# A change to a kernel

A Trainium2 kernel in raw Bass. Each change is traced through the code before it is run; then its result is given, and at the end why.

## The inputs

From the reference program:

~~~python
kernel_name = 'mk_conv_seq_d1_conv_nchw512_abba49'
_drawn_inputs = setup_inputs
def setup_inputs(seed: int = 0):
    np.random.seed(seed)
    _w = jnp.asarray
    def _rec_inputs():
        import jax
        import jax.numpy as jnp
        _gk = jax.random.key(seed)
        x = 7.22e-05 + 1 * jax.random.normal(jax.random.fold_in(_gk, 1), (16, 512, 32, 32), jnp.float32)
        return x
    x = _rec_inputs()
    def _L0_conv_setup():
        import jax, jax.numpy as jnp
        import numpy as np
        import math
        B, C, H, W = (16, 512, 32, 32)
        GROUPS = 32
        EPS = 1e-05
        def group_norm(x, w, b):
            Bx, Cx, Hx, Wx = x.shape
            xg = x.reshape(Bx, GROUPS, Cx // GROUPS, Hx, Wx)
            mean = xg.mean(axis=(2, 3, 4), keepdims=True)
            var = xg.var(axis=(2, 3, 4), keepdims=True)
            xg = (xg - mean) * jax.lax.rsqrt(var + EPS)
            xn = xg.reshape(Bx, Cx, Hx, Wx)
            return xn * w[None, :, None, None] + b[None, :, None, None]
        key = jax.random.key(seed)
        ks = jax.random.split(key, 4)
        x = jax.random.normal(ks[0], (B, C, H, W), dtype=jnp.float32)
        gn_w = jnp.ones((C,), dtype=jnp.float32)
        gn_b = jnp.zeros((C,), dtype=jnp.float32)
        qkv_w = jax.random.normal(ks[1], (3 * C, C), dtype=jnp.float32) * (1.0 / math.sqrt(C))
        qkv_b = jnp.zeros((3 * C,), dtype=jnp.float32)
        out_w = jax.random.normal(ks[2], (C, C), dtype=jnp.float32) * (1.0 / math.sqrt(C))
        out_b = jnp.zeros((C,), dtype=jnp.float32)
        return {'x': x, 'gn_w': gn_w, 'gn_b': gn_b, 'qkv_w': qkv_w, 'qkv_b': qkv_b, 'out_w': out_w, 'out_b': out_b}
    _L0_conv_all = _L0_conv_setup()
    _L0_conv_in = {k: v for k, v in _L0_conv_all.items() if k in ('gn_w', 'gn_b', 'qkv_w', 'qkv_b', 'out_w', 'out_b', )}
    del _L0_conv_all
    return {
        "x": x,
        "L0_conv_gn_w": _L0_conv_in["gn_w"],
        "L0_conv_gn_b": _L0_conv_in["gn_b"],
        "L0_conv_qkv_w": _L0_conv_in["qkv_w"],
        "L0_conv_qkv_b": _L0_conv_in["qkv_b"],
        "L0_conv_out_w": _L0_conv_in["out_w"],
        "L0_conv_out_b": _L0_conv_in["out_b"],
    }
def setup_inputs(seed=0):
    import zlib
    import numpy as np
    out = dict(_drawn_inputs(seed))
    spreads = {'L0_conv_gn_w': (1.0, 0.6),
     'L0_conv_gn_b': (0.0, 0.1),
     'L0_conv_qkv_b': (0.0, 0.1),
     'L0_conv_out_b': (0.0, 0.1)}
    factors = {}
    for name, (base, spread) in spreads.items():
        noise = np.random.default_rng([zlib.crc32(name.encode()), seed]).standard_normal(out[name].shape)
        drawn = base * np.exp(spread * noise) if base else spread * noise
        out[name] = jnp.asarray(drawn.astype(out[name].dtype))
    for name, factor in factors.items():
        out[name] = (out[name] * factor).astype(out[name].dtype)
    return out
~~~

## The kernel

This version passes the check below. Parts that the changes do not touch are left out, as marked.

~~~python
from contextlib import ExitStack
import numpy as np
import concourse.bass as bass
from concourse import mybir
FP32 = mybir.dt.float32
FP32R = mybir.dt.float32r
ALU = mybir.AluOpType
ACT = mybir.ActivationFunctionType
AX = mybir.AxisListType
P = 128
B, C, H, W = 16, 512, 32, 32
N = H * W
GROUPS = 32
EPS = 1e-5
SCALE = 1.0 / float(C) ** 0.5
CT = C // P
MT = N // P
HALF = 512
NB = N // HALF
DMA = 16
T0, S0, V0, A0, UNITS = 0, 8, 36, 44, 52
T_ORDER = [(0, 1), (1, 1), (2, 1), (3, 1), (0, 0), (1, 0), (2, 0), (3, 0)]
A22, S1, A11, S2, S3, A12, S4 = range(7)
PRODUCTS = [(A11, "b11"), (A12, "b21"), (S1, "t1"), (S2, "t2"), (S3, "t3"), (A22, "t4"), (S4, "b22")]
P_A11, P_A12, P_S1, P_S2, P_S3, P_A22, P_S4 = range(7)
T_SUM = {S1: (1, 2), S2: (3, 5), S3: (4, 6), S4: (7, 8)}
BQ, BK, BV, GW, GB, BO = (CT * i for i in range(6))
def attention_kernel(nc, x, wq, wk, wv, wo_t, cols, block_avg, out):
    x_v = x.rearrange("b (k p) n -> b p k n", p=P)
    out_v = out.rearrange("b (k p) n -> b p k n", p=P)
    w_v = [[w.rearrange("(k p) n -> p k n", p=P) for w in pair] for pair in ((wk, wq), (wv, wo_t))]
    ctx = ExitStack()
    with ctx:
        def sb(name, shape, dt=FP32):
            return ctx.enter_context(nc.sbuf_tensor(name, shape, dt))
        def sem(name):
            return ctx.enter_context(nc.semaphore(name))
# ... lines 38 to 42 left out
        stage = sb("stage", [P, 16, HALF])
# ... lines 44 to 59 left out
        key_raw, keybias = sb("key_raw", [P, MT]), sb("keybias", [P, MT])
# ... lines 61 to 63 left out
        stats_d = nc.dram_tensor("stats_d", (C, NB * 6), FP32).ap()
        pair_d = nc.dram_tensor("pair_d", (C, 2), FP32).ap()
        sum_row, inv_row = (nc.dram_tensor(n, (NB, HALF), FP32).ap() for n in ("sum_row", "inv_row"))
        bias_row = nc.dram_tensor("bias_row", (1, N), FP32).ap()
        ring = ctx.enter_context(nc.psum_tensor("ring", [P, 8, HALF], FP32))
# ... lines 69 to 74 left out
        def h_pair(kb, half):
            at = 4 * kb + half
            return stage[:, at:at + 3:2, :]
        h_part_full = {n: stage[:, 8 + 2 * i:10 + 2 * i, :] for i, n in enumerate(("t1", "t2", "t3", "t4"))}
        t_full = {"a21": 4, S1: 6, S2: 12, S3: 8, S4: 10}
        def t_part(t, a, kk):
            return t[:, 8 + 2 * a + kk, :]
        def moving(t_h, t_r, name, kk):
            if name[0] == "t":
                return t_r[:, 2 * (int(name[1]) - 1) + kk, :]
            kb, half = int(name[1]) - 1, int(name[2]) - 1
            return t_h[:, 2 * kb + kk, half * HALF:(half + 1) * HALF]
        def v_part(t, m):
            return t[:, 8 + m, :]
        def p_tiles(t, nb, m, count=1):
            at = 16 * nb + m
            return t[:, at:at + count, :]
        def t_bank(b, j):
            return (j + 1) % 8 if b == 0 else j
        u_bank = [4, 5, 6, 0]
        s_col = sem("cols_loaded")
        s_avg = sem("avg_loaded")
        s_w = [[sem(f"weights{w}_loaded{k}") for k in range(CT)] for w in range(2)]
        s_x = [sem(f"x_loaded{k}") for k in range(CT)]
        s_ones, s_half, s_warm = sem("ones_set"), sem("minus_half_set"), sem("elementwise_ready")
# ... lines 100 to 107 left out
        s_prod_lo = [sem(f"product{w}_lo_done") for w in range(2)]
        s_bb, s_bqk = sem("bias_dot_step"), sem("bias_dot_done")
        s_vec, s_vec_sb = sem("weight_vector_done"), sem("weight_vectors_copied")
        s_unit = sem("unit_done")
# ... lines 112 to 121 left out
        s_bias_out, s_bias_in, s_kb = sem("key_bias_in_dram"), sem("key_bias_spread"), sem("keybias_done")
        s_a21 = sem("a21_copied")
        s_tsum, s_thi, s_tlo = sem("t_part_summed"), sem("t_part_hi_done"), sem("t_part_lo_done")
        s_p1, s_p2, s_p3 = sem("first_product_copied"), sem("second_sum_copied"), sem("third_sum_copied")
        s_c11, s_c12, s_c21, s_c22 = (sem(f"scores{q}_done") for q in ("11", "12", "21", "22"))
# ... lines 127 to 138 left out
        NORM, GSTEP = 8, 4
        def lone_wait(eng, which, count):
            eng.wait_ge(which, count)
            eng.sem_inc(s_carrier, 1)
# ... lines 143 to 156 left out
            def key_bias(b):
                sp.wait_ge(s_dotall, b + 1)
                sp.dma_start(bias_row[:, :], h_full[0:1, 1, :]).then_inc(s_bias_out, DMA)
                sp.wait_ge(s_bias_out, (b + 1) * DMA)
                if b > 0:
                    sp.wait_ge(s_kb, b)
                with nc.allow_non_contiguous_dma(reason="1024 numbers"):
                    sp.dma_start(key_raw[:, :], bias_row[0, :].rearrange("(m p) -> p m", p=P)).then_inc(s_bias_in, DMA)
            def group_stats(n):
                sp.wait_ge(s_stats, (n + 1) * CT * NB)
                sp.dma_start(stats_d.rearrange("(k p) e -> p k e", p=P),
                             stats[:, :, :, :].rearrange("p k s e -> p k (s e)")).then_inc(s_stats_out, DMA)
                sp.wait_ge(s_stats_out, n * DMA)
                sp.dma_start(of_group[:, :], stats_d.rearrange("(g q) e -> g (q e)", g=GROUPS)).then_inc(s_stats_in, DMA)
                sp.wait_ge(s_gstep, n * GSTEP)
                sp.dma_start(pair_d.rearrange("(g q) e -> g q e", g=GROUPS), group_pair[:, :, :]).then_inc(s_pair_out, DMA)
                sp.wait_ge(s_pair_out, n * DMA)
                sp.dma_start(pair[:, :, :], pair_d.rearrange("(k p) e -> p k e", p=P)).then_inc(s_pair_in, DMA)
            def own_sums(b, nb):
                sp.wait_ge(s_allsum, b * 2 + nb + 1)
                sp.dma_start(sum_row[nb:nb + 1, :], stage[0:1, 8 * nb + 1, :]).then_inc(s_sum_out, DMA)
                sp.wait_ge(s_sum_out, (b * 2 + nb + 1) * DMA)
                sp.dma_start(own_sum[:, :], sum_row[nb, :].rearrange("(p f) -> p f", p=P)).then_inc(s_sum_in, DMA)
            def spread_inverses(b, nb):
                sp.wait_ge(s_own, b * 2 + nb + 1)
                sp.dma_start(inv_row[nb, :].rearrange("(p f) -> p f", p=P), own_inv[:, :]).then_inc(s_inv_out, DMA)
                sp.wait_ge(s_inv_out, (b * 2 + nb + 1) * DMA)
                if b + nb > 0:
                    sp.wait_ge(s_scaled, b * 8 + nb * CT)
                sp.dma_start(inv[:, :], inv_row[nb:nb + 1, :].to_broadcast([P, HALF])).then_inc(s_inv, DMA)
# ... lines 187 to 207 left out
        def _(pe):
            def three(ps_out, st_hi, st_lo, m_hi, m_lo, first, last, goes_on=False):
                nc.tensor.matmul(ps_out, st_hi, m_hi, start=first, stop=False, skip_group_check=goes_on)
                nc.tensor.matmul(ps_out, st_hi, m_lo, start=False, stop=False, skip_group_check=goes_on)
                return nc.tensor.matmul(ps_out, st_lo, m_hi, start=False, stop=last, skip_group_check=goes_on)
            def weight_vector(v, dst):
                pe.wait_ge(s_rows_sum[v // 2], DMA)
                for i in range(CT):
                    a = nc.tensor.matmul(dst[:, i:i + 1], weighted[v][:, i * P:(i + 1) * P], ones[:, :],
                                         start=True, stop=True)
                a.then_inc(s_vec, 1)
            def product_step(w, k, banks, between=None):
                pe.wait_ge(s_wlo[w], k + 1)
                for i in range(CT):
                    cs = slice(i * P, (i + 1) * P)
                    if w == 1 and k == 0 and i == CT - 1:
                        pe.wait_ge(s_prod_lo[0], 1)
                    if i == 2 and between:
                        between()
                    a = three(ring[:, banks[i], :], w_hi[w][:, 2 * k, cs], w_lo[w][:, 2 * k, cs],
                              w_hi[w][:, 2 * k + 1, :], w_lo[w][:, 2 * k + 1, :], k == 0, k == CT - 1)
                    if k == CT - 1:
                        a.then_inc(s_prod[w], 1)
            def first_mean():
                pe.wait_ge(s_avg, DMA)
                pe.wait_ge(s_aggr, CT)
                nc.tensor.matmul(ps_mean, avg[:, :], mv[:, :, 0], start=True, stop=True).then_inc(s_mean, 1)
            def first_vectors():
                pe.wait_ge(s_norm, 5)
                pe.wait_ge(s_ones, 1)
                weight_vector(0, ps_kd)
                weight_vector(1, ps_tb)
# ... lines 240 to 244 left out
                product_step(1, k, u_bank, first_vectors if k == CT - 1 else None)
            def t_bank_free(b, j):
                if b > 0:
                    pe.wait_ge(s_scaled, (b - 1) * 8 + j + 1)
                elif j < 3:
                    pe.wait_ge(s_prod_lo[0], CT)
                elif j < 6:
                    pe.wait_ge(s_prod_lo[1], j - 2)
                elif j == 6:
                    pe.wait_ge(s_vec_sb, 3)
                else:
                    pe.wait_ge(s_prod_lo[1], CT)
            def t_bank_read(b, bank):
                j = [t_bank(b, j) for j in range(8)].index(bank)
                if j < 2:
                    pe.wait_ge(s_a21, b * 2 + j + 1)
                else:
                    pe.wait_ge(s_tsum, b * 8 + (1, 2, 4, 6, 7, 8)[j - 2])
            def t_units(b):
                for j, (i, half) in enumerate(T_ORDER):
# ... lines 265 to 270 left out
                    for k in range(CT):
                        if j == 0:
                            pe.wait_ge(s_hlo, b * CT + k + 1)
                        a = three(at, g_hi[:, k, cs], g_lo[:, k, cs], h_hi[:, k, here], h_lo[:, k, here],
                                  k == 0, k == CT - 1)
                    a.then_inc(s_unit, 1)
            def score_products(b):
                for p, (a, name) in enumerate(PRODUCTS):
                    own_bank = p in (P_A12, P_S1, P_S4)
                    for i in range(CT):
                        cs = slice(i * P, (i + 1) * P)
                        if i == 0:
                            pe.wait_ge(s_tlo, b * 14 + 2 * a + 2)
                            if name[0] == "t":
                                pe.wait_ge(s_hplo, b * 4 + int(name[1]))
                        if p in (P_A11, P_A12):
                            t_bank_read(b, 4 * own_bank + i)
                        elif p == P_S1:
                            pe.wait_ge(s_c11, b * 4 + i + 1)
                        elif p == P_S2:
                            pe.wait_ge(s_p1, b * 4 + i + 1)
                        elif p == P_S3:
                            pe.wait_ge(s_p2, b * 4 + i + 1)
# ... lines 294 to 299 left out
                        for kk in range(2):
                            m = three(at, t_part(r_hi, a, kk)[:, cs], t_part(r_lo, a, kk)[:, cs],
                                      moving(h_hi, r_hi, name, kk), moving(h_lo, r_lo, name, kk),
                                      opens and kk == 0, kk == 1, not opens)
                        m.then_inc(s_unit, 1)
            def v_units(b):
                for m in range(MT):
# ... lines 307 to 337 left out
        def _(act):
            def weight_part(w, k):
                act.wait_ge(s_w[w][k], 2 * DMA)
                nc.scalar.activation(w_hi[w][:, 2 * k:2 * k + 2, :], raw[w][:, 2 * k:2 * k + 2, :],
                                     ACT.Copy).then_inc(s_whi[w], 1)
            def product_part(w, i, dst, src):
                act.wait_ge(s_prod[w], i + 1)
                nc.scalar.activation(dst[:, i, :], src, ACT.Identity).then_inc(s_prod_hi[w], 1)
            def h_hi_part(k):
                nc.scalar.activation(h_hi[:, k, :], xs[:, k, :], ACT.Identity, bias=h_bias[:, k:k + 1],
                                     scale=h_scale[:, k:k + 1]).then_inc(s_hhi, 1)
            def h_full_part(k, done):
                nc.scalar.activation(h_full[:, k, :], xs[:, k, :], ACT.Identity, bias=h_bias[:, k:k + 1],
                                     scale=h_scale[:, k:k + 1]).then_inc(done, 1)
            def h_combined_part(b, c):
                act.wait_ge(s_hsum, b * 4 + c + 1)
                nc.scalar.activation(r_hi[:, 2 * c:2 * c + 2, :], stage[:, 8 + 2 * c:10 + 2 * c, :],
                                     ACT.Copy).then_inc(s_hphi, 1)
            def wq_wk_rows(k):
                act.wait_ge(s_wlo[0], k + 1)
                for side, bias in ((0, BQ), (1, BK)):
                    rows = raw[0][:, 2 * k + side, :]
                    nc.scalar.activation(rows, rows, ACT.Identity,
                                         scale=col[:, bias + k:bias + k + 1]).then_inc(s_rows[0], 1)
            def first_full(k):
                act.wait_ge(s_rows_sum[0], DMA)
                if k == CT - 1:
                    act.wait_ge(s_vec, 2)
                h_full_part(k, s_first[k])
# ... lines 367 to 389 left out
            for c in range(CT):
                h_combined_part(0, c)
            act.wait_ge(s_vec_sb, 2)
            def copy_a21(b, kk):
                act.wait_ge(s_unit, b * UNITS + T0 + kk + 1)
                if kk == 0:
                    act.wait_ge(s_dot, (b + 1) * CT)
                nc.scalar.activation(stage[:, t_full["a21"] + kk, :], ring[:, t_bank(b, kk), :], ACT.Identity,
                                     bias=t_bias[:, kk:kk + 1]).then_inc(s_a21, 1)
            def t_direct_part(b, a, kk):
                j = {A22: 2, A11: 4, A12: 6}[a] + kk
                i = T_ORDER[j][0]
                act.wait_ge(s_unit, b * UNITS + T0 + j + 1)
                nc.scalar.activation(t_part(r_hi, a, kk), ring[:, t_bank(b, j), :], ACT.Identity,
                                     bias=t_bias[:, i:i + 1]).then_inc(s_thi, 1)
            def t_sum_part(b, a, kk):
                act.wait_ge(s_tsum, b * 8 + T_SUM[a][kk])
                nc.scalar.activation(t_part(r_hi, a, kk), stage[:, t_full[a] + kk, :], ACT.Copy).then_inc(s_thi, 1)
            def copy_scores(b, p, i, m, to, done):
                act.wait_ge(s_unit, b * UNITS + S0 + 4 * p + i + 1)
                nc.scalar.activation(stage[:, to, :], ring[:, i, :], ACT.Identity,
                                     bias=keybias[:, m:m + 1]).then_inc(done, 1)
            def shift_input(b, k):
                if b == 0 and k == 0:
                    act.wait_ge(s_vec_sb, 3)
                nc.scalar.activation(xs[:, k, :], xs[:, k, :], ACT.Identity,
                                     bias=out_bias[:, k:k + 1]).then_inc(s_shifted, 1)
            def exponential(b, nb, q):
                act.wait_ge(s_sub, b * 8 + nb * CT + q + 1)
                here = stage[:, 8 * nb + 2 * q:8 * nb + 2 * q + 2, :]
                nc.scalar.activation(here, here, ACT.Exp, scale=SCALE).then_inc(s_exp, 1)
            def p_part(b, nb, q):
                act.wait_ge(s_exp, b * 8 + nb * CT + q + 1)
                if nb == 0 and q == 0:
                    act.wait_ge(s_unit, b * UNITS + V0)
                nc.scalar.activation(p_tiles(r_hi, nb, 2 * q, 2), stage[:, 8 * nb + 2 * q:8 * nb + 2 * q + 2, :],
                                     ACT.Copy).then_inc(s_phi, 1)
            def v_hi_part(b, m):
                act.wait_ge(s_unit, b * UNITS + V0 + m + 1)
                nc.scalar.activation(v_part(r_hi, m), ring[:, m, :], ACT.Identity).then_inc(s_vhi, 1)
            for b in range(B):
                copy_a21(b, 0)
                copy_a21(b, 1)
                for kk in range(2):
                    t_direct_part(b, A22, kk)
                for kk in range(2):
                    t_sum_part(b, S1, kk)
                for kk in range(2):
                    t_direct_part(b, A11, kk)
                for a in (S2, S3):
                    for kk in range(2):
                        t_sum_part(b, a, kk)
                for kk in range(2):
                    t_direct_part(b, A12, kk)
                for kk in range(2):
                    t_sum_part(b, S4, kk)
                act.wait_ge(s_kb, b + 1)
                for i in range(CT):
                    copy_scores(b, P_A11, i, i, i, s_p1)
                for k in range(CT):
                    shift_input(b, k)
                act.wait_ge(s_tlo, (b + 1) * 14)
                for i in range(CT):
                    copy_scores(b, P_S2, i, i, 8 + i, s_p2)
                for i in range(CT):
# ... lines 455 to 465 left out
                exponential(b, 0, 3)
                v_hi_part(b, 2)
                p_part(b, 0, 3)
                v_hi_part(b, 3)
                v_hi_part(b, 4)
                v_hi_part(b, 5)
                exponential(b, 1, 0)
                p_part(b, 1, 0)
                v_hi_part(b, 6)
                v_hi_part(b, 7)
                for q in range(1, CT):
                    exponential(b, 1, q)
                    p_part(b, 1, q)
                if b + 1 < B:
                    act.wait_ge(s_affine, (b + 1) * 3)
                    act.wait_ge(s_unit, b * UNITS + A0)
                    for k in range(CT):
                        if k == 0:
                            act.wait_ge(s_sum_out, (b * 2 + 1) * DMA)
                        h_full_part(k, s_hf)
                        h_hi_part(k)
                    for c in range(CT):
                        if c == 0:
                            act.wait_ge(s_unit, b * UNITS + A0 + CT)
                        h_combined_part(b + 1, c)
        @block.gpsimd
        def _(pool):
            nc.gpsimd.memset(minus_half[:, :], -0.5).then_inc(s_half, 1)
            pool.wait_ge(s_half, 1)
            nc.gpsimd.tensor_tensor(rstd[:, :], minus_half[:, :], minus_half[:, :], ALU.add).then_inc(s_warm, 1)
            def rows(w, k):
                return raw[0][:, 2 * k:2 * k + 2, :] if w == 0 else wo_rows[k][:, :]
            def add_rows(w):
                sides = 2 - w
                pool.wait_ge(s_rows[w], 2 * sides)
                nc.gpsimd.dma_start(rows(w, 2), rows(w, 0), accum_op=ALU.add).then_inc(s_even[w], DMA)
                pool.wait_ge(s_rows[w], 4 * sides)
                nc.gpsimd.dma_start(rows(w, 3), rows(w, 1), accum_op=ALU.add).then_inc(s_odd[w], DMA)
            def sum_rows(w):
                pool.wait_ge(s_even[w], DMA)
                pool.wait_ge(s_odd[w], DMA)
                nc.gpsimd.dma_start(rows(w, 3), rows(w, 2), accum_op=ALU.add).then_inc(s_rows_sum[w], DMA)
# ... lines 508 to 514 left out
            def key_dot_all(b):
                lone_wait(pool, s_dot, (b + 1) * CT)
                nc.gpsimd.partition_all_reduce(h_full[:, 1, :], h_full[:, 0, :], P,
                                               bass.bass_isa.ReduceOp.add).then_inc(s_dotall, 1)
            def max_all(b, nb):
                lone_wait(pool, s_rmax[nb], (b + 1) * 7)
                if nb == 1:
                    pool.wait_ge(s_sub, b * 8 + CT)
                nc.gpsimd.partition_all_reduce(all_max[:, :], run_max[nb][:, :], P,
                                               bass.bass_isa.ReduceOp.max).then_inc(s_allmax, 1)
            def sum_all(b, nb):
                lone_wait(pool, s_tree, b * 6 + nb * 3 + 3)
                nc.gpsimd.partition_all_reduce(stage[:, 8 * nb + 1, :], stage[:, 8 * nb, :], P,
                                               bass.bass_isa.ReduceOp.add).then_inc(s_allsum, 1)
            def add_output(b, nb, c):
                n = b * 8 + nb * CT + c
                here = slice(nb * HALF, (nb + 1) * HALF)
                if nb == 0:
                    pool.wait_ge(s_sent[c], (b + 1) * DMA)
                pool.wait_ge(s_scaled, n + 1)
                nc.gpsimd.dma_start(out_v[b, :, c, here], scaled[n % 3][:, :],
                                    accum_op=ALU.add).then_inc(s_added[n % 3], DMA)
# ... lines 537 to 555 left out
        def _(dve):
# ... lines 557 to 561 left out
            def weight_rest(w, k):
                dve.wait_ge(s_whi[w], k + 1)
                here = slice(2 * k, 2 * k + 2)
                nc.vector.tensor_tensor(w_lo[w][:, here, :], raw[w][:, here, :], w_hi[w][:, here, :].bitcast(FP32),
                                        ALU.subtract).then_inc(s_wlo[w], 1)
            def product_rest(w, i, dst_lo, dst_hi, src):
                dve.wait_ge(s_prod_hi[w], i + 1)
                nc.vector.tensor_tensor(dst_lo[:, i, :], src, dst_hi[:, i, :].bitcast(FP32),
                                        ALU.subtract).then_inc(s_prod_lo[w], 1)
            def stats_part(n, q):
                k, half = q // NB, q % NB
                if half == 0:
                    dve.wait_ge(s_x[k], (n + 1) * DMA)
                nc.vector.bn_stats(stats[:, k, half, :], xs[:, k, half * HALF:(half + 1) * HALF]).then_inc(s_stats, 1)
            def first_stats_close():
                lone_wait(dve, s_stats, CT * NB)
                for k in range(CT):
                    nc.vector.bn_aggr(mv[:, k, :], stats[:, k, :, :].rearrange("p s e -> p (s e)")).then_inc(s_aggr, 1)
            def first_about_mean():
                dve.wait_ge(s_mean, 1)
                nc.vector.tensor_copy(gmean[:, :], ps_mean).then_inc(s_norm, 1)
                nc.vector.tensor_tensor(dmean[:, :], ps_mean, mv[:, :, 0], ALU.subtract).then_inc(s_norm, 1)
                dve.wait_ge(s_norm, 2)
                nc.vector.tensor_tensor(shift[:, :], dmean[:, :], dmean[:, :], ALU.mult).then_inc(s_norm, 1)
                dve.wait_ge(s_norm, 3)
                nc.vector.tensor_tensor(spread[:, :], shift[:, :], mv[:, :, 1], ALU.add).then_inc(s_norm, 1)
            def first_variance():
                dve.wait_ge(s_var, 1)
                nc.vector.tensor_scalar(veps[:, :], ps_var, EPS, None, ALU.add).then_inc(s_norm, 1)
            def first_affine():
                dve.wait_ge(s_rstd, 1)
                nc.vector.tensor_tensor(h_scale[:, :], rstd[:, :], col[:, GW:GW + CT], ALU.mult).then_inc(s_norm, 1)
                dve.wait_ge(s_norm, 6)
                nc.vector.tensor_tensor(shift[:, :], h_scale[:, :], gmean[:, :], ALU.mult).then_inc(s_norm, 1)
                dve.wait_ge(s_norm, 7)
                nc.vector.tensor_tensor(h_bias[:, :], col[:, GB:GB + CT], shift[:, :], ALU.subtract).then_inc(s_norm, 1)
            def h_rest(n, k):
                if n == 0:
                    dve.wait_ge(s_first[k], 1)
                else:
                    dve.wait_ge(s_hf, (n - 1) * CT + k + 1)
                dve.wait_ge(s_hhi, n * CT + k + 1)
                nc.vector.tensor_tensor(h_lo[:, k, :], h_full[:, k, :], h_hi[:, k, :].bitcast(FP32),
                                        ALU.subtract).then_inc(s_hlo, 1)
            def h_combined(n):
                f = h_part_full
                if n == 0:
                    dve.wait_ge(s_rows[1], CT)
                    for k in range(CT):
                        dve.wait_ge(s_first[k], 1)
                else:
                    dve.wait_ge(s_sum_out, n * 2 * DMA)
                    dve.wait_ge(s_hf, n * CT)
                nc.vector.tensor_tensor(f["t1"], h_pair(0, 1), h_pair(0, 0), ALU.subtract).then_inc(s_hsum, 1)
                dve.wait_ge(s_hsum, n * 4 + 1)
                nc.vector.tensor_tensor(f["t2"], f["t1"], h_pair(1, 1), ALU.subtract).then_inc(s_hsum, 1)
                nc.vector.tensor_tensor(f["t3"], h_pair(1, 1), h_pair(0, 1), ALU.subtract).then_inc(s_hsum, 1)
                dve.wait_ge(s_hsum, n * 4 + 2)
                nc.vector.tensor_tensor(f["t4"], h_pair(1, 0), f["t2"], ALU.add).then_inc(s_hsum, 1)
            def h_combined_rest(n, c):
                dve.wait_ge(s_hphi, n * 4 + c + 1)
                nc.vector.tensor_tensor(r_lo[:, 2 * c:2 * c + 2, :], stage[:, 8 + 2 * c:10 + 2 * c, :],
                                        r_hi[:, 2 * c:2 * c + 2, :].bitcast(FP32), ALU.subtract).then_inc(s_hplo, 1)
            def key_dot(n, k):
                acc = h_full[:, 0, :]
                if k == 0:
                    dve.wait_ge(s_hsum, n * 4 + 4)
                    dve.wait_ge(s_hlo, (n + 1) * CT)
                    a = nc.vector.tensor_scalar(acc, acc, k_dir[:, 0:1], None, ALU.mult)
                else:
                    dve.wait_ge(s_dot, n * CT + k)
                    a = nc.vector.scalar_tensor_tensor(acc, h_full[:, k, :], k_dir[:, k:k + 1], acc, ALU.mult,
                                                       ALU.add)
                a.then_inc(s_dot, 1)
            def key_bias(n):
                dve.wait_ge(s_bias_in, (n + 1) * DMA)
                nc.vector.tensor_scalar(keybias[:, :], key_raw[:, :], bqk[:, :], None, ALU.add).then_inc(s_kb, 1)
            def first_full(k):
                dve.wait_ge(s_even[0], DMA)
                dve.wait_ge(s_odd[0], DMA)
                dve.wait_ge(s_norm, NORM)
                nc.vector.tensor_scalar(h_full[:, k, :], xs[:, k, :], h_scale[:, k:k + 1], h_bias[:, k:k + 1],
                                        ALU.mult, ALU.add).then_inc(s_first[k], 1)
            for k in range(CT):
                weight_rest(0, k)
# ... lines 647 to 665 left out
            dve.wait_ge(s_vec, 2)
            nc.vector.tensor_copy(k_dir[:, :], ps_kd).then_inc(s_vec_sb, 1)
            nc.vector.tensor_copy(t_bias[:, :], ps_tb).then_inc(s_vec_sb, 1)
            for i in range(CT):
                product_rest(1, i, u_lo, u_hi, ring[:, u_bank[i], :])
            h_combined(0)
            dve.wait_ge(s_vec_sb, 2)
            for k in range(CT):
                key_dot(0, k)
            dve.wait_ge(s_vec, 3)
            nc.vector.tensor_tensor(out_bias[:, :], ps_ob, col[:, BO:BO + CT], ALU.add).then_inc(s_vec_sb, 1)
            for c in range(CT):
                h_combined_rest(0, c)
            dve.wait_ge(s_bqk, 1)
            def t_direct_rest(b, a, kk):
                j = {A22: 2, A11: 4, A12: 6}[a] + kk
                i = T_ORDER[j][0]
                dve.wait_ge(s_thi, b * 14 + 2 * a + kk + 1)
                nc.vector.scalar_tensor_tensor(t_part(r_lo, a, kk), ring[:, t_bank(b, j), :], t_bias[:, i:i + 1],
                                               t_part(r_hi, a, kk).bitcast(FP32), ALU.add,
                                               ALU.subtract).then_inc(s_tlo, 1)
            def t_sum(b, a, kk):
                j = {S1: 2, S2: 4, S3: 4, S4: 6}[a] + kk
                i = T_ORDER[j][0]
                if a in (S1, S3):
                    dve.wait_ge(s_a21, b * 2 + kk + 1)
                    other = t_full["a21"]
                else:
                    summand = {S2: S1, S4: S2}[a]
                    dve.wait_ge(s_tsum, b * 8 + T_SUM[summand][kk])
                    other = t_full[summand]
                if kk == 0:
                    dve.wait_ge(s_hplo, (b + 1) * 4)
                nc.vector.scalar_tensor_tensor(stage[:, t_full[a] + kk, :], ring[:, t_bank(b, j), :], t_bias[:, i:i + 1],
                                               stage[:, other + kk, :], ALU.add,
                                               ALU.add if a in (S1, S4) else ALU.subtract).then_inc(s_tsum, 1)
            def t_sum_rest(b, a, kk):
                dve.wait_ge(s_thi, b * 14 + 2 * a + kk + 1)
                nc.vector.tensor_tensor(t_part(r_lo, a, kk), stage[:, t_full[a] + kk, :],
                                        t_part(r_hi, a, kk).bitcast(FP32), ALU.subtract).then_inc(s_tlo, 1)
            def add_scores(b, p, i, to, copied, done):
                dve.wait_ge(copied, b * 4 + i + 1)
                dve.wait_ge(s_unit, b * UNITS + S0 + 4 * p + i + 1)
                nc.vector.tensor_tensor(stage[:, to, :], stage[:, to, :], ring[:, CT + i, :], ALU.add).then_inc(done, 1)
            def max_step(b, nb, step, m, ready, count):
                dve.wait_ge(ready, count)
                first = stage[:, (0, 12)[nb], :]
                if step == 1 and b > 0:
                    dve.wait_ge(s_added[nb], (b * 8 - nb + 2) // 3 * DMA)
                if step > 1:
                    dve.wait_ge(s_rmax[nb], b * 7 + step - 1)
                    first = run_max[nb][:, :]
                nc.vector.tensor_tensor(run_max[nb][:, :], first, stage[:, 8 * nb + m, :], ALU.max).then_inc(s_rmax[nb], 1)
            def subtract_max(b, nb, q):
                if q == 0:
                    dve.wait_ge(s_allmax, b * 2 + nb + 1)
                here = stage[:, 8 * nb + 2 * q:8 * nb + 2 * q + 2, :]
                nc.vector.tensor_tensor(here, here, all_max[:, :].rearrange("p (o n) -> p o n", o=1).to_broadcast(
                    [P, 2, HALF]), ALU.subtract).then_inc(s_sub, 1)
            def p_rest(b, nb, q):
                dve.wait_ge(s_phi, b * 8 + nb * CT + q + 1)
                nc.vector.tensor_tensor(p_tiles(r_lo, nb, 2 * q, 2), stage[:, 8 * nb + 2 * q:8 * nb + 2 * q + 2, :],
                                        p_tiles(r_hi, nb, 2 * q, 2).bitcast(FP32), ALU.subtract).then_inc(s_plo, 1)
            def v_rest(b, m):
                dve.wait_ge(s_vhi, b * 8 + m + 1)
                nc.vector.tensor_tensor(v_part(r_lo, m), ring[:, m, :], v_part(r_hi, m).bitcast(FP32),
                                        ALU.subtract).then_inc(s_vlo, 1)
            def sum_tree(b, nb):
                at, e = b * 6 + nb * 3, 8 * nb
                dve.wait_ge(s_plo, b * 8 + nb * CT + CT)
                nc.vector.tensor_tensor(stage[:, e:e + 4, :], stage[:, e:e + 4, :], stage[:, e + 4:e + 8, :],
                                        ALU.add).then_inc(s_tree, 1)
                dve.wait_ge(s_tree, at + 1)
                nc.vector.tensor_tensor(stage[:, e:e + 2, :], stage[:, e:e + 2, :], stage[:, e + 2:e + 4, :],
                                        ALU.add).then_inc(s_tree, 1)
                dve.wait_ge(s_tree, at + 2)
                nc.vector.tensor_tensor(stage[:, e, :], stage[:, e, :], stage[:, e + 1, :], ALU.add).then_inc(s_tree, 1)
            def inverse(b, nb):
                dve.wait_ge(s_sum_in, (b * 2 + nb + 1) * DMA)
                if b + nb > 0:
                    dve.wait_ge(s_inv_out, (b * 2 + nb) * DMA)
                nc.vector.reciprocal(own_inv[:, :], own_sum[:, :]).then_inc(s_own, 1)
            def scale_output(b, nb, c):
                n = b * 8 + nb * CT + c
                dve.wait_ge(s_inv, (b * 2 + nb + 1) * DMA)
                dve.wait_ge(s_unit, b * UNITS + A0 + nb * CT + c + 1)
                if n >= 3:
                    dve.wait_ge(s_added[n % 3], n // 3 * DMA)
                nc.vector.tensor_tensor(scaled[n % 3][:, :], ring[:, CT * nb + c, :], inv[:, :],
                                        ALU.mult).then_inc(s_scaled, 1)
            def group_variance(n):
                at = (n - 1) * GSTEP
                dve.wait_ge(s_stats_in, n * DMA)
                nc.vector.bn_aggr(group_mv[:, :], of_group[:, :]).then_inc(s_gstep, 1)
                dve.wait_ge(s_gstep, at + 1)
                nc.vector.tensor_scalar(group_veps[:, :], group_mv[:, 1:2], EPS, None, ALU.add).then_inc(s_gstep, 1)
            def group_spread(n):
                channels = [GROUPS, C // GROUPS]
                dve.wait_ge(s_grstd, n)
                nc.vector.tensor_copy(group_pair[:, :, 0], group_mv[:, 0:1].to_broadcast(channels)).then_inc(s_gstep, 1)
                nc.vector.tensor_copy(group_pair[:, :, 1], group_rstd[:, 0:1].to_broadcast(channels)).then_inc(s_gstep, 1)
            def affine_pair(n):
                at = (n - 1) * 3
                dve.wait_ge(s_pair_in, n * DMA)
                nc.vector.tensor_tensor(h_scale[:, :], pair[:, :, 1], col[:, GW:GW + CT], ALU.mult).then_inc(s_affine, 1)
                dve.wait_ge(s_affine, at + 1)
                nc.vector.tensor_tensor(shift[:, :], h_scale[:, :], pair[:, :, 0], ALU.mult).then_inc(s_affine, 1)
                dve.wait_ge(s_affine, at + 2)
                nc.vector.tensor_tensor(h_bias[:, :], col[:, GB:GB + CT], shift[:, :], ALU.subtract).then_inc(s_affine, 1)
            for b in range(B):
                more = b + 1 < B
                for kk in range(2):
                    t_direct_rest(b, A22, kk)
                    t_sum(b, S1, kk)
                if b > 0:
                    scale_output(b - 1, 1, 3)
                for kk in range(2):
                    t_sum_rest(b, S1, kk)
                for kk in range(2):
                    t_direct_rest(b, A11, kk)
                    t_sum(b, S2, kk)
                    t_sum(b, S3, kk)
                for a in (S2, S3):
                    for kk in range(2):
                        t_sum_rest(b, a, kk)
                key_bias(b)
                for kk in range(2):
                    t_direct_rest(b, A12, kk)
                    t_sum(b, S4, kk)
                for kk in range(2):
                    t_sum_rest(b, S4, kk)
                for i in range(CT):
                    add_scores(b, P_A12, i, i, s_p1, s_c11)
                    if i > 0:
                        max_step(b, 0, i, i, s_c11, b * 4 + i + 1)
                if more:
                    for q in range(CT * NB):
                        stats_part(b + 1, q)
                for i in range(CT):
                    add_scores(b, P_S1, i, 12 + i, s_p3, s_c22)
                    if i > 0:
                        max_step(b, 1, i, CT + i, s_c22, b * 4 + i + 1)
                for i in range(CT):
                    max_step(b, 0, CT + i, CT + i, s_c21, b * 4 + i + 1)
                for i in range(CT):
                    add_scores(b, P_S4, i, 8 + i, s_p2, s_c12)
                    max_step(b, 1, CT + i, i, s_c12, b * 4 + i + 1)
                if more:
                    group_variance(b + 1)
                subtract_max(b, 0, 0)
                subtract_max(b, 0, 1)
                v_rest(b, 0)
                p_rest(b, 0, 0)
                subtract_max(b, 0, 2)
                v_rest(b, 1)
                p_rest(b, 0, 1)
                subtract_max(b, 0, 3)
                v_rest(b, 2)
                p_rest(b, 0, 2)
                v_rest(b, 3)
                p_rest(b, 0, 3)
                v_rest(b, 4)
                if more:
                    group_spread(b + 1)
                sum_tree(b, 0)
                v_rest(b, 5)
                subtract_max(b, 1, 0)
                subtract_max(b, 1, 1)
                v_rest(b, 6)
                v_rest(b, 7)
                if more:
                    affine_pair(b + 1)
                p_rest(b, 1, 0)
                subtract_max(b, 1, 2)
                p_rest(b, 1, 1)
                subtract_max(b, 1, 3)
                p_rest(b, 1, 2)
                p_rest(b, 1, 3)
                sum_tree(b, 1)
                inverse(b, 0)
                if more:
                    h_rest(b + 1, 0)
                scale_output(b, 0, 0)
                if more:
                    h_rest(b + 1, 1)
                scale_output(b, 0, 1)
                if more:
                    h_rest(b + 1, 2)
                    h_rest(b + 1, 3)
                scale_output(b, 0, 2)
                inverse(b, 1)
                if more:
                    h_combined(b + 1)
                scale_output(b, 0, 3)
                if more:
                    for k in range(CT):
                        key_dot(b + 1, k)
                scale_output(b, 1, 0)
                if more:
                    h_combined_rest(b + 1, 0)
                    h_combined_rest(b + 1, 1)
                scale_output(b, 1, 1)
                if more:
                    h_combined_rest(b + 1, 2)
                    h_combined_rest(b + 1, 3)
                scale_output(b, 1, 2)
            scale_output(B - 1, 1, 3)
def kernel(x, L0_conv_gn_w, L0_conv_gn_b, L0_conv_qkv_w, L0_conv_qkv_b, L0_conv_out_w, L0_conv_out_b):
    import concourse.bacc as bacc
    from concourse.bass_utils import run_bass_kernel_spmd
# ... lines 876 to 887 left out
    ins = [nc.dram_tensor(n, a.shape, mybir.dt.from_np(a.dtype), kind="ExternalInput").ap() for n, a in arrays.items()]
    out = nc.dram_tensor("out", (B, C, N), FP32, kind="ExternalOutput").ap()
# ... lines 890 to 893 left out
~~~

## The check

Each version is built for the chip and then run in the instruction-level simulator with its race detector on. The run must end, and the outputs must be finite and agree with the reference within bounds. A version can fail by a data race, a semaphore race, a deadlock, NaN or inf, wrong values, a read of memory that it has not written, or a refusal by the build. The simulator fills memory that was never written with NaN and refuses most reads of bytes that still belong to an earlier tile. The race detector takes semaphore waits and drains, with what follows from them, as order. Queue order serves between TensorE's matmuls and transposes, except in the row-tile case below; on another engine it does not order a compute instruction's write after an earlier compute instruction's read, whatever the distance. It also counts as data races, when nothing orders them, two engines on one PSUM bank and 32-partition quadrant, reads included; two matmuls from different row tiles of one tiling mode into one bank and quadrant; and two Pool instructions in which different Q7 cores both read or both write the same 16 partitions, the cores being counted from each operand's start partition. A wait on an engine's compute instruction covers its earlier compute instructions. Most reads of SBUF or PSUM bytes last written under another tensor's name are refused, padding included.

## Change 1, to the kernel above

~~~diff
--- before.py
+++ after.py
@@ -24,6 +24,7 @@
 PRODUCTS = [(A11, "b11"), (A12, "b21"), (S1, "t1"), (S2, "t2"), (S3, "t3"), (A22, "t4"), (S4, "b22")]
 P_A11, P_A12, P_S1, P_S2, P_S3, P_A22, P_S4 = range(7)
 T_SUM = {S1: (1, 2), S2: (3, 5), S3: (4, 6), S4: (7, 8)}
+T_SPLIT = {A22: 0, A11: 2, A12: 4, S1: 6, S2: 8, S3: 10, S4: 12}
 BQ, BK, BV, GW, GB, BO = (CT * i for i in range(6))
 def attention_kernel(nc, x, wq, wk, wv, wo_t, cols, block_avg, out):
     x_v = x.rearrange("b (k p) n -> b p k n", p=P)
@@ -90,7 +91,7 @@
             at = 16 * nb + m
             return t[:, at:at + count, :]
         def t_bank(b, j):
-            return (j + 1) % 8 if b == 0 else j
+            return (1, 2, 3, 4, 0, 5, 6, 7)[j] if b == 0 else j
         u_bank = [4, 5, 6, 0]
         s_col = sem("cols_loaded")
         s_avg = sem("avg_loaded")
@@ -248,12 +249,10 @@
                     pe.wait_ge(s_scaled, (b - 1) * 8 + j + 1)
                 elif j < 3:
                     pe.wait_ge(s_prod_lo[0], CT)
-                elif j < 6:
-                    pe.wait_ge(s_prod_lo[1], j - 2)
-                elif j == 6:
+                elif j < 7:
+                    pe.wait_ge(s_prod_lo[1], (1, CT, 2, 3)[j - 3])
+                else:
                     pe.wait_ge(s_vec_sb, 3)
-                else:
-                    pe.wait_ge(s_prod_lo[1], CT)
             def t_bank_read(b, bank):
                 j = [t_bank(b, j) for j in range(8)].index(bank)
                 if j < 2:
@@ -280,7 +279,7 @@
                     for i in range(CT):
                         cs = slice(i * P, (i + 1) * P)
                         if i == 0:
-                            pe.wait_ge(s_tlo, b * 14 + 2 * a + 2)
+                            pe.wait_ge(s_tlo, b * 14 + T_SPLIT[a] + 2)
                             if name[0] == "t":
                                 pe.wait_ge(s_hplo, b * 4 + int(name[1]))
                         if p in (P_A11, P_A12):
@@ -405,7 +404,12 @@
             def t_sum_part(b, a, kk):
                 act.wait_ge(s_tsum, b * 8 + T_SUM[a][kk])
                 nc.scalar.activation(t_part(r_hi, a, kk), stage[:, t_full[a] + kk, :], ACT.Copy).then_inc(s_thi, 1)
+            def copy_first(b, i):
+                act.wait_ge(s_bias_out, (b + 1) * DMA)
+                act.wait_ge(s_unit, b * UNITS + S0 + 4 * P_A11 + i + 1)
+                nc.scalar.activation(stage[:, i, :], ring[:, i, :], ACT.Identity).then_inc(s_p1, 1)
             def copy_scores(b, p, i, m, to, done):
+                act.wait_ge(s_kb, b + 1)
                 act.wait_ge(s_unit, b * UNITS + S0 + 4 * p + i + 1)
                 nc.scalar.activation(stage[:, to, :], ring[:, i, :], ACT.Identity,
                                      bias=keybias[:, m:m + 1]).then_inc(done, 1)
@@ -428,24 +432,22 @@
                 act.wait_ge(s_unit, b * UNITS + V0 + m + 1)
                 nc.scalar.activation(v_part(r_hi, m), ring[:, m, :], ACT.Identity).then_inc(s_vhi, 1)
             for b in range(B):
-                copy_a21(b, 0)
-                copy_a21(b, 1)
+                if b > 0:
+                    for kk in range(2):
+                        copy_a21(b, kk)
+                for a in (A22, A11):
+                    for kk in range(2):
+                        t_direct_part(b, a, kk)
+                if b == 0:
+                    for kk in range(2):
+                        copy_a21(b, kk)
                 for kk in range(2):
-                    t_direct_part(b, A22, kk)
-                for kk in range(2):
-                    t_sum_part(b, S1, kk)
-                for kk in range(2):
-                    t_direct_part(b, A11, kk)
-                for a in (S2, S3):
+                    t_direct_part(b, A12, kk)
+                for a in (S1, S2, S3, S4):
                     for kk in range(2):
                         t_sum_part(b, a, kk)
-                for kk in range(2):
-                    t_direct_part(b, A12, kk)
-                for kk in range(2):
-                    t_sum_part(b, S4, kk)
-                act.wait_ge(s_kb, b + 1)
                 for i in range(CT):
-                    copy_scores(b, P_A11, i, i, i, s_p1)
+                    copy_first(b, i)
                 for k in range(CT):
                     shift_input(b, k)
                 act.wait_ge(s_tlo, (b + 1) * 14)
@@ -469,13 +471,15 @@
                 v_hi_part(b, 3)
                 v_hi_part(b, 4)
                 v_hi_part(b, 5)
-                exponential(b, 1, 0)
-                p_part(b, 1, 0)
-                v_hi_part(b, 6)
-                v_hi_part(b, 7)
-                for q in range(1, CT):
+                for q in range(2):
                     exponential(b, 1, q)
                     p_part(b, 1, q)
+                v_hi_part(b, 6)
+                exponential(b, 1, 2)
+                p_part(b, 1, 2)
+                v_hi_part(b, 7)
+                exponential(b, 1, 3)
+                p_part(b, 1, 3)
                 if b + 1 < B:
                     act.wait_ge(s_affine, (b + 1) * 3)
                     act.wait_ge(s_unit, b * UNITS + A0)
@@ -634,6 +638,8 @@
                                                        ALU.add)
                 a.then_inc(s_dot, 1)
             def key_bias(n):
+                if n == 0:
+                    dve.wait_ge(s_bqk, 1)
                 dve.wait_ge(s_bias_in, (n + 1) * DMA)
                 nc.vector.tensor_scalar(keybias[:, :], key_raw[:, :], bqk[:, :], None, ALU.add).then_inc(s_kb, 1)
             def first_full(k):
@@ -669,18 +675,17 @@
             for i in range(CT):
                 product_rest(1, i, u_lo, u_hi, ring[:, u_bank[i], :])
             h_combined(0)
+            for c in range(CT):
+                h_combined_rest(0, c)
             dve.wait_ge(s_vec_sb, 2)
             for k in range(CT):
                 key_dot(0, k)
             dve.wait_ge(s_vec, 3)
             nc.vector.tensor_tensor(out_bias[:, :], ps_ob, col[:, BO:BO + CT], ALU.add).then_inc(s_vec_sb, 1)
-            for c in range(CT):
-                h_combined_rest(0, c)
-            dve.wait_ge(s_bqk, 1)
             def t_direct_rest(b, a, kk):
                 j = {A22: 2, A11: 4, A12: 6}[a] + kk
                 i = T_ORDER[j][0]
-                dve.wait_ge(s_thi, b * 14 + 2 * a + kk + 1)
+                dve.wait_ge(s_thi, b * 14 + T_SPLIT[a] + kk + 1)
                 nc.vector.scalar_tensor_tensor(t_part(r_lo, a, kk), ring[:, t_bank(b, j), :], t_bias[:, i:i + 1],
                                                t_part(r_hi, a, kk).bitcast(FP32), ALU.add,
                                                ALU.subtract).then_inc(s_tlo, 1)
@@ -700,9 +705,16 @@
                                                stage[:, other + kk, :], ALU.add,
                                                ALU.add if a in (S1, S4) else ALU.subtract).then_inc(s_tsum, 1)
             def t_sum_rest(b, a, kk):
-                dve.wait_ge(s_thi, b * 14 + 2 * a + kk + 1)
+                dve.wait_ge(s_thi, b * 14 + T_SPLIT[a] + kk + 1)
                 nc.vector.tensor_tensor(t_part(r_lo, a, kk), stage[:, t_full[a] + kk, :],
                                         t_part(r_hi, a, kk).bitcast(FP32), ALU.subtract).then_inc(s_tlo, 1)
+            def add_first(b, i):
+                if i == 0:
+                    dve.wait_ge(s_kb, b + 1)
+                dve.wait_ge(s_p1, b * 4 + i + 1)
+                dve.wait_ge(s_unit, b * UNITS + S0 + 4 * P_A12 + i + 1)
+                nc.vector.scalar_tensor_tensor(stage[:, i, :], ring[:, CT + i, :], keybias[:, i:i + 1], stage[:, i, :],
+                                               ALU.add, ALU.add).then_inc(s_c11, 1)
             def add_scores(b, p, i, to, copied, done):
                 dve.wait_ge(copied, b * 4 + i + 1)
                 dve.wait_ge(s_unit, b * UNITS + S0 + 4 * p + i + 1)
@@ -774,28 +786,30 @@
                 nc.vector.tensor_tensor(h_bias[:, :], col[:, GB:GB + CT], shift[:, :], ALU.subtract).then_inc(s_affine, 1)
             for b in range(B):
                 more = b + 1 < B
+                if b == 0:
+                    for a in (A22, A11):
+                        for kk in range(2):
+                            t_direct_rest(b, a, kk)
                 for kk in range(2):
-                    t_direct_rest(b, A22, kk)
+                    if b > 0:
+                        t_direct_rest(b, A22, kk)
                     t_sum(b, S1, kk)
                 if b > 0:
                     scale_output(b - 1, 1, 3)
                 for kk in range(2):
-                    t_sum_rest(b, S1, kk)
-                for kk in range(2):
-                    t_direct_rest(b, A11, kk)
+                    if b > 0:
+                        t_direct_rest(b, A11, kk)
                     t_sum(b, S2, kk)
                     t_sum(b, S3, kk)
-                for a in (S2, S3):
+                for kk in range(2):
+                    t_direct_rest(b, A12, kk)
+                    t_sum(b, S4, kk)
+                for a in (S1, S2, S3, S4):
                     for kk in range(2):
                         t_sum_rest(b, a, kk)
                 key_bias(b)
-                for kk in range(2):
-                    t_direct_rest(b, A12, kk)
-                    t_sum(b, S4, kk)
-                for kk in range(2):
-                    t_sum_rest(b, S4, kk)
                 for i in range(CT):
-                    add_scores(b, P_A12, i, i, s_p1, s_c11)
+                    add_first(b, i)
                     if i > 0:
                         max_step(b, 0, i, i, s_c11, b * 4 + i + 1)
                 if more:
@@ -807,11 +821,11 @@
                         max_step(b, 1, i, CT + i, s_c22, b * 4 + i + 1)
                 for i in range(CT):
                     max_step(b, 0, CT + i, CT + i, s_c21, b * 4 + i + 1)
+                if more:
+                    group_variance(b + 1)
                 for i in range(CT):
                     add_scores(b, P_S4, i, 8 + i, s_p2, s_c12)
                     max_step(b, 1, CT + i, i, s_c12, b * 4 + i + 1)
-                if more:
-                    group_variance(b + 1)
                 subtract_max(b, 0, 0)
                 subtract_max(b, 0, 1)
                 v_rest(b, 0)
@@ -825,48 +839,43 @@
                 v_rest(b, 3)
                 p_rest(b, 0, 3)
                 v_rest(b, 4)
+                subtract_max(b, 1, 0)
+                subtract_max(b, 1, 1)
+                v_rest(b, 5)
+                subtract_max(b, 1, 2)
+                subtract_max(b, 1, 3)
+                v_rest(b, 6)
+                p_rest(b, 1, 0)
+                v_rest(b, 7)
                 if more:
                     group_spread(b + 1)
                 sum_tree(b, 0)
-                v_rest(b, 5)
-                subtract_max(b, 1, 0)
-                subtract_max(b, 1, 1)
-                v_rest(b, 6)
-                v_rest(b, 7)
+                p_rest(b, 1, 1)
+                p_rest(b, 1, 2)
+                p_rest(b, 1, 3)
                 if more:
                     affine_pair(b + 1)
-                p_rest(b, 1, 0)
-                subtract_max(b, 1, 2)
-                p_rest(b, 1, 1)
-                subtract_max(b, 1, 3)
-                p_rest(b, 1, 2)
-                p_rest(b, 1, 3)
                 sum_tree(b, 1)
+                if more:
+                    for k in range(CT - 1):
+                        h_rest(b + 1, k)
                 inverse(b, 0)
                 if more:
-                    h_rest(b + 1, 0)
-                scale_output(b, 0, 0)
-                if more:
-                    h_rest(b + 1, 1)
-                scale_output(b, 0, 1)
-                if more:
-                    h_rest(b + 1, 2)
                     h_rest(b + 1, 3)
-                scale_output(b, 0, 2)
+                    h_combined(b + 1)
+                for c in range(CT):
+                    scale_output(b, 0, c)
                 inverse(b, 1)
-                if more:
-                    h_combined(b + 1)
-                scale_output(b, 0, 3)
                 if more:
                     for k in range(CT):
                         key_dot(b + 1, k)
+                    h_combined_rest(b + 1, 0)
+                    h_combined_rest(b + 1, 1)
                 scale_output(b, 1, 0)
                 if more:
-                    h_combined_rest(b + 1, 0)
-                    h_combined_rest(b + 1, 1)
+                    h_combined_rest(b + 1, 2)
                 scale_output(b, 1, 1)
                 if more:
-                    h_combined_rest(b + 1, 2)
                     h_combined_rest(b + 1, 3)
                 scale_output(b, 1, 2)
             scale_output(B - 1, 1, 3)
~~~

### Trace

1. Hunks in order.
- New table `T_SPLIT`.
- `t_bank` for b=0 becomes (1,2,3,4,0,5,6,7); `t_bank_free` gets new `s_prod_lo[1]` counts.
- `score_products` waits on `s_tlo` by `T_SPLIT`.
- ACT: new `copy_first` (stage 0..3, no bias), an `s_kb` wait in `copy_scores`, reordered t parts, reordered exponentials.
- DVE `key_bias` takes the `s_bqk` wait; `h_combined_rest(0, c)` goes before the key dots.
- DVE: `T_SPLIT` in the rests, new `add_first`, reordered t section, `group_variance`, subtracts, trees, `h_rest`, `h_combined`, scales.

2. First-batch banks. `u_bank = [4, 5, 6, 0]`. j=0..2 take banks 1..3 after `s_prod_lo[0]` 4. j=3 takes bank 4 after count 1, which is u part 0. j=4 takes bank 0 after CT, which is u part 3. j=5 takes bank 5 after 2, j=6 takes bank 6 after 3. j=7 takes bank 7 after `s_vec_sb` 3, the wait that bank 7 had as j=6. Each count matches the part in that bank, and `product_rest` itself waits on ACT's read.

3. Releases to the score products. `t_bank_read` inverts the map: b=0 banks 0..3 give j=4,0,1,2, so `s_tsum` 4, `s_a21` 1 and 2, `s_tsum` 1; banks 4..7 give j=3,5,6,7, so 2, 6, 7, 8. DVE issues sums as S1,S1,S2,S3,S2,S3,S4,S4, counts 1..8; the last reads of j=4,5,6,7 are 4,6,7,8. Direct rests of the same bank stand before the sum, and a wait covers earlier DVE work. The map is consistent.

4. Counts of `s_thi` and `s_tlo`. ACT: A22 1,2; A11 3,4; A12 5,6; S1 7,8; S2 9,10; S3 11,12; S4 13,14. DVE at b=0 does A22, A11, A12, S1..S4 rests; at b=7 it does A22 and A11 inside the sum loops, then A12, S1..S4. Both agree with `T_SPLIT` 0,2,4,6,8,10,12, and 14 per batch remains.

5. Can ACT and DVE be on one t bank together? S1 reads j=2+kk; `t_direct_rest` has waited `s_thi` for that j first, also at b=0 where all four direct rests lead. S2 and S3 follow A11's direct rest, S4 follows A12's. ACT's only other t reads are j=0,1, which DVE does not read. No overlap.

6. Does b=0 block? ACT takes A22 and A11 (units 3..6), whose banks need only `s_prod_lo`. Then `copy_a21` waits `s_dot` 4, which DVE gives before its loop. A12 needs unit 8, so `s_vec_sb` 3, from `out_bias`, also before the loop. `h_combined_rest(0, c)` waits `s_hphi`, given by ACT before it waits `s_vec_sb` 2, and that is issued ahead of `h_combined(0)`. No cycle appears. Some lines of `t_units` and of the set-up are left out, so the placement of the third weight vector is unseen; it preceded j=6 before, hence j=7 now.

7. Stage regions in the t section. S1 goes to slots 6,7, a21 to 4,5 (old `h_full`), S2 to 12,13, S3 to 8,9, S4 to 10,11 (old t3, t1, t2). `copy_a21` follows `s_dot`, and `t_sum` follows `s_a21`, so key-dot reads are complete. `dve.wait_ge(s_hplo, (b + 1) * 4)` closes the combined-part reads. Summands are awaited through `T_SUM`.

8. `copy_first` writes stage 0..3 without `s_kb`. Slots 2,3 are `h_full[:, 1, :]`, read by the DMA to `bias_row`, and slots 0,1 are read by the Pool reduction. `act.wait_ge(s_bias_out, (b + 1) * DMA)` stands after the DMA, which stands after `s_dotall`. That store issues after the reduction, so both readers are covered. Increments of 16 come one DMA at a time, since SP waits each, so the full-count rule of the Trainium skill's DMA: Bandwidth & Descriptors holds.

9. `add_first` operands: a PSUM tensor, a `[P,1]` scalar and an SBUF tensor; one PSUM tensor input is within what PSUM — Partial Sum Buffer allows VectorE. Value: A11 product + A12 product + `keybias[:, i]`, as before. `s_p1` orders ACT's write, `s_kb` orders the keybias write, `s_unit` the PE write, and `s_c11` still releases banks 4..7 for P_S1.

10. Is keybias rewritten while its new DVE reader is unordered? `key_bias(b)` waits `s_bias_in`, which follows SP's `s_dotall` wait, which follows Pool's `s_dot` wait on key dots of b. Those stand after `add_first(b-1)` on DVE, so the chain covers the read. ACT's readers of b-1 are covered by `s_thi` of b. `bqk` is awaited in `key_bias(0)`, its first printed use.

11. Removed `act.wait_ge(s_kb, b + 1)`: later `copy_scores` carry it. `shift_input` writes xs; its DVE readers precede the key dots or sums already awaited. Slots 8 upward still follow `s_tlo` (b+1)*14.

12. Middle section. DVE now does all subtracts of nb=1 before `sum_tree(b, 0)`. `subtract_max(b, 1, 0)` needs `max_all(b, 1)`, which needs `s_sub` b*8+4 and `s_rmax[1]`, both earlier. If Pool issued `sum_all(b, 0)` first, a cycle would follow. Pool's loop is in omitted lines; the explicit `s_sub` wait in `max_all` would be redundant after a tree wait, so the printed text points to the maximum first.

13. ACT against DVE there: v_hi 5, then exp/p of q=0,1 (subs 5,6), v_hi 6, q=2, v_hi 7, q=3. DVE's `v_rest` 6 needs subs 5,6, done before it; `v_rest` 7 needs sub 7, done too. `p_rest` counts are monotone; `sum_tree(0)` at b*8+4 is already met by the fourth rest.

14. Tail. `h_combined(b+1)` now waits `s_sum_out` (2b+2)*16 before any scale of nb=0. That needs `sum_all(b, 1)`, whose tree is earlier, and SP passing `spread_inverses(b, 0)`, which needs `inverse(b, 0)`: it stands before. SP's `s_scaled` b*8 is met by `scale_output(b-1, 1, 3)`. An output addition ahead of `sum_all(b, 1)` on Pool would block; that order is unseen. `h_rest` 0..2 wait ACT, which waits `s_sum_out` (2b+1)*16, independent of `inverse`.

15. `inverse(b, 1)` keeps its `s_inv_out` wait. `h_combined_rest` writes r_lo 0..7 behind `s_hphi`, and ACT held that for unit A0+4, so PE reads of nb=0 tiles are finished. Scales keep their order, so `s_added` counts stand. `group_variance` moves ahead of the last scores and depends only on statistics issued earlier; `group_spread` precedes `affine_pair`, which precedes the ACT work it feeds.

16. Weighing: no printed line yields a fault. The riskiest new access is `copy_first` on stage 0..3, closed by `act.wait_ge(s_bias_out, (b + 1) * DMA)`. The remaining doubt is a deadlock through Pool's unseen order. The forecast is that the version passes.

Verdict before the run: it passes the check (chance of passing: 82 in 100).

### Result

The version passed the check. It also gave the right result on a Trainium2 chip.

## Why change 1 passed

A near version failed with a data race:

~~~text
RaceCondition: Single-core race (core 0)
READ(keybias) without proper synchronization with prior op WRITE(keybias) which is DVE instruction #83, but this READ is only synchronized with DVE instructions through #74.
Prior Instruction I-14571 : DVE TensorScalarPtr wait:S[key_bias_spread]>=16 out=[dt.float32@keybias_set:[[8, 128], [1, 8]]] in=[dt.float32@key_raw_set:[[8, 128], [1, 8]], dt.float32@bqk_set:[[1, 128], [1, 1]]] op0=AluOpType.add reverse0=False op1=AluOpType.bypass reverse1=False apply_transpose=False is_tensor_scalar_addr=False is_scalar_tensor_tensor=False is_tensor_tensor_scan=False negate_second_output=False  update:S[keybias_done]++1
[cut]
~~~

From that version to this one:

~~~diff
--- before.py
+++ after.py
@@ -710,4 +710,6 @@
                                         t_part(r_hi, a, kk).bitcast(FP32), ALU.subtract).then_inc(s_tlo, 1)
             def add_first(b, i):
+                if i == 0:
+                    dve.wait_ge(s_kb, b + 1)
                 dve.wait_ge(s_p1, b * 4 + i + 1)
                 dve.wait_ge(s_unit, b * UNITS + S0 + 4 * P_A12 + i + 1)
~~~

The easiest place to break is `add_first`. It now reads `keybias[:, i:i + 1]` on the Vector engine as a per-partition scalar, and the write stands just before the loop on the same queue, in `key_bias(b)`. In the kernel before the change only ACT read `keybias`, behind `act.wait_ge(s_kb, b + 1)`. That wait is gone ahead of the first copies, and `copy_first` carries no bias, so `s_p1` no longer implies that `keybias` is written.

The line that keeps it right is `dve.wait_ge(s_kb, b + 1)` at `i == 0`; one wait serves all four reads.

The near version lacks only those two lines. Its message names a read of `keybias` against the write by DVE instruction #83, waiting on `key_bias_spread` at 16, so the first batch. The read is ordered only through #74. Counting back eight `t_sum_rest` calls from #83 makes #74 likely the last `t_sum` of S4, which ACT awaits through `s_tsum` before it gives `s_p1`.

The deciding rule is that queue order does not make a same-engine read-after-write safe. It follows from the check's text, which takes semaphore waits and drains as order and lets queue order serve only between TensorE instructions, and the Trainium skill's VectorE: DVE Perf Modes says the pipeline flush after each op, also called DRAIN, does not make it safe either. Whether the near version goes wrong on a chip was not run.

The trace in hindsight. The forecast was right. Step 9 decided it: "`s_kb` orders the keybias write" is the very wait whose absence fails in the near version, though the last step ranked `copy_first` as riskier. Steps 12 and 14 left the Pool order open, and step 6 the placement of the third weight vector; these rested on left-out lines. The passing run settles that no deadlock arises from them. Recounted and in agreement: `s_tsum` 4, 1, 2, 6, 7, 8, the `T_SPLIT` offsets, and the `s_sum_out` value (2b+2)*16.

To carry over. When a change moves the use of a small per-partition operand onto the engine that writes it, check for a semaphore wait or an explicit drain between that write and the first read, since the wait that protected the old reader on another engine does not by itself serve the new one.
